# A change to a kernel

A Trainium2 kernel in raw Bass. Each change is traced through the code before it is run; then its result is given, and at the end why.

## The inputs

From the reference program:

~~~python
kernel_name = 'mk_macaron_d1_jaxref_r4_4761e6'
_drawn_inputs = setup_inputs
def setup_inputs(seed: int=0):
    np.random.seed(seed)
    _w = jnp.asarray
    def _L0_attn_setup():
        import jax, jax.numpy as jnp
        import numpy as np
        H = 256
        B_SZ = 4
        L = 512
        key = jax.random.key(seed)
        ks = jax.random.split(key, 7)
        s_in = 1.0 / np.sqrt(H)
        x = jax.random.normal(ks[0], (B_SZ, L, H), dtype=jnp.float32)
        W_proj = jax.random.uniform(ks[1], (4 * H, H), minval=-s_in, maxval=s_in, dtype=jnp.float32)
        W_delta = jax.random.uniform(ks[2], (H, H), minval=-s_in, maxval=s_in, dtype=jnp.float32)
        b_delta = jax.random.uniform(ks[3], (H,), minval=-s_in, maxval=s_in, dtype=jnp.float32)
        A = 0.02 * jax.random.normal(ks[4], (1, 1, H), dtype=jnp.float32)
        Bp = 0.02 * jax.random.normal(ks[5], (1, H, 1), dtype=jnp.float32)
        D = jnp.ones((1,), dtype=jnp.float32)
        return {'x': x, 'W_proj': W_proj, 'A': A, 'Bp': Bp, 'D': D, 'W_delta': W_delta, 'b_delta': b_delta}
    _L0_attn_in = _L0_attn_setup()
    def _L0_ffn_setup():
        import math
        import jax, jax.numpy as jnp
        import numpy as np
        CAPACITY_FACTOR = 1.25
        key = jax.random.key(seed)
        ks = jax.random.split(key, 5)
        B, S, H, F, E = (4, 1024, 256, 256, 32)
        scale_in = 1.0 / math.sqrt(H)
        scale_mid = 1.0 / math.sqrt(F)
        return {'x': jax.random.normal(ks[0], (B, S, H), dtype=jnp.float32), 'w_router': jax.random.normal(ks[1], (H, E), dtype=jnp.float32) * scale_in, 'w_gate': jax.random.normal(ks[2], (E, H, F), dtype=jnp.float32) * scale_in, 'w_up': jax.random.normal(ks[3], (E, H, F), dtype=jnp.float32) * scale_in, 'w_down': jax.random.normal(ks[4], (E, F, H), dtype=jnp.float32) * scale_mid}
    _L0_ffn_in = _L0_ffn_setup()
    _d = {'L0_attn_x': _L0_attn_in['x'], 'L0_attn_W_proj': _L0_attn_in['W_proj'], 'L0_attn_A': _L0_attn_in['A'], 'L0_attn_Bp': _L0_attn_in['Bp'], 'L0_attn_D': _L0_attn_in['D'], 'L0_attn_W_delta': _L0_attn_in['W_delta'], 'L0_attn_b_delta': _L0_attn_in['b_delta'], 'L0_ffn_w_router': _L0_ffn_in['w_router'], 'L0_ffn_w_gate': _L0_ffn_in['w_gate'], 'L0_ffn_w_up': _L0_ffn_in['w_up'], 'L0_ffn_w_down': _L0_ffn_in['w_down']}
    _x0 = _d['L0_attn_x']
    _d['L0_attn_x'] = jax.random.normal(jax.random.fold_in(jax.random.key(seed), 1), (8, 2048, 256), dtype=_x0.dtype)
    del _x0
    return _d
def setup_inputs(seed=0):
    import zlib
    import numpy as np
    out = dict(_drawn_inputs(seed))
    spreads = {}
    factors = {}
    for name, (base, spread) in spreads.items():
        noise = np.random.default_rng([zlib.crc32(name.encode()), seed]).standard_normal(out[name].shape)
        drawn = base * np.exp(spread * noise) if base else spread * noise
        out[name] = jnp.asarray(drawn.astype(out[name].dtype))
    for name, factor in factors.items():
        out[name] = (out[name] * factor).astype(out[name].dtype)
    return out
~~~

## The kernel

This version passes the check below. Parts that the changes do not touch are left out, as marked.

~~~python
from contextlib import ExitStack
import concourse.bass as bass
from concourse import mybir
ALU = mybir.AluOpType
ACT = mybir.ActivationFunctionType
AX = mybir.AxisListType.X
F32 = mybir.dt.float32
F32R = mybir.dt.float32r
BF16 = mybir.dt.bfloat16
U32 = mybir.dt.uint32
P = 128
H = 256
HC = H // P
E = 32
F = 256
BATCH, SEQ = 8, 2048
T = BATCH * SEQ
NT = T // P
TB = SEQ // P
CAP = -(-5 * T // (4 * E))
ET = CAP // P
DROP = E * CAP
CH = 2
NC = TB // CH
NU = BATCH * NC
CT = CH * P
EPS = 1e-5
# ... lines 28 to 32 left out
HX = H + 2
BIG = 3 << 20
XR, RR = 3, 4
NQ4 = NT // 4
PASSED = {}
def apart(eng):
    eng.sem_inc(PASSED[eng.engine], 1)
class Count:
    def __init__(self, sem, credit=0):
        self.sem, self.credit = sem, credit
    def at(self, n):
        assert n + self.credit >= 1
        return n + self.credit
    def grant(self, eng):
        eng.sem_inc(self.sem, self.credit)
class Links:
    def __init__(self, sem):
        self.sem, self.n = sem, 0
    def next(self):
        self.n += 1
        return self.n
def macaron(nc, x, w_proj0, w_delta_t, w_c, w_c_t, w_r_t, a_vec, b_vec, d_vec, b_delta,
            w_router, w_gate, w_up, w_down, c_f32, c_bf16, c_u32, out):
    with ExitStack() as ctx:
# ... lines 57 to 60 left out
        def sem(name):
            names[0] += 1
            return ctx.enter_context(nc.semaphore(f"{name}_{names[0]}"))
        def count(name, credit=0):
            return Count(sem(name), credit)
        for eng in (nc.vector, nc.scalar, nc.gpsimd):
            PASSED[eng.engine] = sem("passed")
        x1_rows = nc.dram_tensor("x1_rows", [T, HX], F32, kind="Internal").ap()
# ... lines 69 to 93 left out
        class Stream:
# ... lines 95 to 103 left out
            def pair(self, n):
                b = (n + 2 * self.first) // NC % XR
                return self.X[:, b, CH * n % TB:CH * n % TB + CH, 0:H]
            def tile(self, k):
                return self.X[:, (k + 4 * self.first) // TB % XR, k % TB, 0:H]
            def quarter(self, q, w):
                return self.X[:, (q + self.first) // 4 % XR, 4 * (q % 4):4 * (q % 4) + 4, 0:w]
            def moment(self, k, n, which):
                return self.X[:, (k + 4 * self.first) // TB % XR, k % TB:k % TB + n, H + which]
            def load(self, sp, q):
# ... lines 114 to 116 left out
                sp.dma_start(self.quarter(q, self.w_in), self.src[q]).then_inc(self.loaded[slot], 16)
            def arrived(self, eng, q):
                use, slot = divmod(q + self.first, self.SLOTS)
                eng.wait_ge(self.loaded[slot], 16 * (use + 1))
# ... lines 121 to 127 left out
        class Tail:
            def __init__(self, stack, tag, rows_ring, own, turn_banks, logit_banks, count_bank, raw_bank, spare_bank, groups, stream, slots):
                self.bt, self.bl, self.bc, self.br = turn_banks, logit_banks, count_bank, raw_bank
                self.banks = [spare_bank if lo else logit_banks[t % len(logit_banks)] for t, lo, hi in CHOICES]
                self.groups, self.stream, self.slots, self.xr = groups, stream, slots, rows_ring
                self.own = own
                self.group_of = [g for g, (lo, hi) in enumerate(groups) for _ in range(lo, hi)]
                s = lambda shape, dt=F32, name="r": sb(shape, dt, stack, name)
                gt = CH * max(hi - lo for lo, hi in groups)
                self.bs = s([P, 2, gt, 6])
                self.mv = s([P, 2, gt, 2])
                self.rb, self.nb, self.ve, self.mn = (s([P, RR, TB]) for _ in range(4))
                self.s1, self.s2 = s([P, RR, TB]), s([P, RR, TB])
                self.xn = s([P, rows_ring, TB, RW], F32, "xn")
                self.xt = s([P, 2, HC, 2 * CH, P])
                self.lt = s([P, 2, P])
                self.d = s([P, TB, E])
                self.cand = s([P, TB, E])
                self.oh = s([P, 2, E * (TB + 1)], BF16)
                self.sums = s([P, 2, E * (TB + 1)], BF16)
                self.small = s([P, 2, 9, TB])
                self.slot = s([P, rows_ring, TB], U32)
                self.stats_in = count(f"{tag}_bn")
                self.stats = count(f"{tag}_stats")
                self.rdone = count(f"{tag}_rstd", 2)
                self.scaled = count(f"{tag}_scaled")
# ... lines 154 to 160 stand in the diff
                self.turned = count(f"{tag}_turned")
                self.evac = count(f"{tag}_evac", 3)
                self.raw = count(f"{tag}_raw_logits", 2)
# ... lines 164 to 181 left out
            def rows(self, tile, c):
                n = CHOICES[c][2] - CHOICES[c][1] + 1
                return tile[:, c % 2, 0:E * n].rearrange("p (e t) -> p e t", t=n)
            def dve_stats(self, dve, n):
                lo = self.groups[self.group_of[n]][0]
                for j in range(CH):
                    ins = dve.bn_stats(self.bs[:, self.group_of[n] % 2, CH * (n - lo) + j, :],
                                       self.stream.tile(CH * n + j))
                ins.then_inc(self.stats_in.sem, 1)
            def dve_aggr(self, dve, g):
                lo, hi = self.groups[g]
                dve.wait_ge(self.rdone.sem, self.rdone.at(g - 1))
                dve.wait_ge(self.stats_in.sem, self.stats_in.at(hi))
                apart(dve)
# ... lines 196 to 200 left out
            def pool_rstd(self, pool, g):
                lo, hi = self.groups[g]
                t, r, n = lo // NC, lo // NC % RR, CH * (hi - lo)
                k = slice(CH * lo % TB, CH * lo % TB + n)
                if lo % NC == 0:
                    pool.wait_ge(self.ready.sem, self.ready.at(min(t - 3, BATCH - 2)))
# ... lines 207 to 209 left out
                apart(pool)
                links = self.pool_links
                nc.gpsimd.tensor_scalar(self.ve[:, r, k], self.mv[:, g % 2, 0:n, 1], EPS, None, ALU.add)
                nc.gpsimd.tensor_scalar(self.mn[:, r, k], self.mv[:, g % 2, 0:n, 0], -1.0, None,
                                        ALU.mult).then_inc(links.sem, 1)
                pool.wait_ge(links.sem, links.next())
                apart(pool)
                nc.gpsimd.tensor_tensor(self.rb[:, r, k], self.ve[:, r, k], NHALF[:, 0:n],
                                        ALU.pow).then_inc(links.sem, 1)
                pool.wait_ge(links.sem, links.next())
                apart(pool)
                nc.gpsimd.tensor_tensor(self.nb[:, r, k], self.mn[:, r, k], self.rb[:, r, k],
                                        ALU.mult).then_inc(self.rdone.sem, 1)
                nc.gpsimd.tensor_scalar(self.s1[:, r, k], self.rb[:, r, k], 0.5, 1.0, ALU.mult, ALU.add)
                pool.wait_ge(self.rdone.sem, self.rdone.at(g + 1))
                apart(pool)
                nc.gpsimd.tensor_scalar(self.s2[:, r, k], self.nb[:, r, k], 0.5, None,
                                        ALU.mult).then_inc(self.scaled.sem, 1)
            def dve_moments(self, dve, g):
                lo, hi = self.groups[g]
                r, n = lo // NC % RR, CH * (hi - lo)
                k = slice(CH * lo % TB, CH * lo % TB + n)
                if self.own and g - 2 < self.own:
                    dve.wait_ge(self.rdone.sem, self.rdone.at(g - 1))
                dve.wait_ge(self.stats_in.sem, self.stats_in.at(hi))
                apart(dve)
# ... lines 236 to 238 left out
                dve.wait_ge(self.aggregated.sem, self.aggregated.at(g - self.own + 1))
                dve.tensor_scalar(self.mn[:, r, k], self.mv[:, g % 2, 0:n, 0], -1.0, None, ALU.mult)
                dve.tensor_scalar(self.ve[:, r, k], self.mv[:, g % 2, 0:n, 1], EPS, None,
                                  ALU.add).then_inc(self.stats.sem, 1)
            def act_rstd(self, act, g):
                lo, hi = self.groups[g]
                t, r, n = lo // NC, lo // NC % RR, CH * (hi - lo)
                k = slice(CH * lo % TB, CH * lo % TB + n)
                if lo % NC == 0:
                    act.wait_ge(self.ready.sem, self.ready.at(min(t - 3, BATCH - 2)))
                act.wait_ge(self.stats.sem, self.stats.at(g + 1))
                if g - self.own >= 2:
                    act.wait_ge(self.powered.sem, self.powered.at(g - self.own - 1))
                apart(act)
                act.activation(self.ln[:, g % 2, 0:n], self.ve[:, r, k], ACT.Ln).then_inc(self.logged.sem, 1)
                act.wait_ge(self.logged.sem, self.logged.at(g - self.own + 1))
                act.activation(self.rb[:, r, k], self.ln[:, g % 2, 0:n], ACT.Exp, scale=-0.5).then_inc(self.powered.sem, 1)
            def dve_factors(self, dve, g):
                lo, hi = self.groups[g]
                t, r, n = lo // NC, lo // NC % RR, CH * (hi - lo)
                k = slice(CH * lo % TB, CH * lo % TB + n)
# ... lines 260 to 262 left out
                if self.own:
                    dve.wait_ge(self.rdone.sem, self.rdone.at(g))
                    dve.wait_ge(self.scaled.sem, self.scaled.at(g))
                dve.wait_ge(self.powered.sem, self.powered.at(g - self.own + 1))
# ... lines 267 to 284 stand in the diff
                pool.wait_ge(self.scaled.sem, self.scaled.at(self.group_of[n] + 1))
                apart(pool)
                for j in range(CH):
                    k = CH * n % TB + j
                    x_t = self.stream.tile(CH * n + j)
# ... lines 290 to 296 stand in the diff
                apart(pool)
# ... lines 298 to 304 stand in the diff
                    sp.wait_ge(self.scattered[k], 16 * TB * len(range(k, BATCH, self.xr)))
            def act_setup(self, act):
                self.evac.grant(act)
                self.kept.grant(act)
                self.normed.grant(act)
            def act_norm(self, act, n):
                t = n // NC
                if n % NC == 0 and t >= self.xr:
                    act.wait_ge(self.scattered[t % self.xr], 16 * TB * (t // self.xr))
                act.wait_ge(self.rdone.sem, self.rdone.at(self.group_of[n] + 1))
                apart(act)
                for j in range(CH):
                    k = CH * n % TB + j
                    ins = act.activation(self.xn[:, t % self.xr, k, 0:H], self.stream.tile(CH * n + j), ACT.Identity,
                                         bias=self.nb[:, t % RR, k:k + 1], scale=self.rb[:, t % RR, k:k + 1])
# ... lines 320 to 331 left out
            def act_base(self, act, n):
                t = n // NC
                if self.own:
                    act.wait_ge(self.based.sem, self.based.at(n))
                act.wait_ge(self.normed.sem, self.normed.at(n + 1))
                act.wait_ge(self.scaled.sem, self.scaled.at(self.group_of[n] + 1))
                apart(act)
                for j in range(CH):
                    k = CH * n % TB + j
                    x_t = self.stream.tile(CH * n + j)
                    ins = act.activation(x_t, x_t, ACT.Identity, bias=self.s2[:, t % RR, k:k + 1],
                                         scale=self.s1[:, t % RR, k:k + 1])
                ins.then_inc(self.based.sem, 1)
            def act_exp(self, act, c):
                n = CHOICES[c][2] - CHOICES[c][1]
                act.wait_ge(self.chosen.sem, self.chosen.at(c + 1))
                act.activation(self.d[:, 0:n], self.d[:, 0:n], ACT.Exp).then_inc(self.expd.sem, 1)
# ... lines 349 to 392 left out
            def dve_empty(self, dve):
# ... lines 394 to 396 left out
                dve.tensor_tensor(free, mid(PLACE, E), last(ps[:, self.bc, 0:E], ET), ALU.is_ge).then_inc(links.sem, 1)
                dve.wait_ge(links.sem, links.next())
                dve.tensor_scalar(free, free, float(BIG), None, ALU.mult).then_inc(links.sem, 1)
                dve.wait_ge(links.sem, links.next())
                dve.tensor_copy(EMPTY[:], free)
            def post(self, dve, c, step):
# ... lines 403 to 408 left out
                lg = ps[:, self.banks[c], :].rearrange("p (t e) -> p t e", e=E)[:, tiles]
                ct = ps[:, self.bc, 0:n * E].rearrange("p (e t) -> p e t", t=n)
                mx, rr, se, gt, ci, acc, t1, t2, std = (s[:, k, 0:n] for k in range(9))
                row = self.xn[:, t % self.xr, tiles]
                if step == 0:
                    dve.wait_ge(self.logits.sem, self.logits.at(NC // 2 * t + hi // CH // 2))
                    dve.reduce_max(mx, lg, AX).then_inc(links.sem, 1)
                    dve.wait_ge(links.sem, links.next())
                    dve.tensor_tensor(d, lg, last(mx, E), ALU.subtract).then_inc(self.shifted.sem, 1)
                if step == 1:
                    dve.wait_ge(self.shifted.sem, self.shifted.at(c + 1))
                    dve.scalar_tensor_tensor(cand, d, 0.0, mid(REV, n), ALU.is_ge,
                                             ALU.mult).then_inc(self.chosen.sem, 1)
                    dve.wait_ge(self.chosen.sem, self.chosen.at(c + 1))
                    dve.reduce_max(rr, cand, AX).then_inc(links.sem, 1)
                    dve.wait_ge(links.sem, links.next())
                    dve.tensor_tensor(oh[:, :, 1:], last(REV, n), mid(rr, E), ALU.is_equal).then_inc(self.hot.sem, 1)
# ... lines 426 to 428 left out
                if step == 2:
                    dve.wait_ge(self.hot.sem, self.hot.at(2 * c + 2))
                    dve.tensor_tensor_scan(sums.rearrange("p e t -> p (e t)"), FRESH[n][:], oh.rearrange("p e t -> p (e t)"),
                                           0.0, ALU.mult, ALU.add).then_inc(self.ohd.sem, 1)
                if step == 3:
                    dve.tensor_tensor(std, self.ve[:, t % RR, tiles], self.rb[:, t % RR, tiles], ALU.mult)
                    dve.tensor_scalar(row[:, :, R_B], self.mn[:, t % RR, tiles], -1.0, None, ALU.mult)
                    dve.tensor_copy(row[:, :, R_ID].bitcast(U32), TOK[:, TB * t + lo:TB * t + hi])
                if step == 4:
                    dve.wait_ge(self.expd.sem, self.expd.at(c + 1))
                    dve.reduce_sum(se, d, AX).then_inc(links.sem, 1)
                    dve.wait_ge(links.sem, links.next())
                    dve.tensor_scalar(row[:, :, R_A], std, 0.5, None, ALU.add)
                    dve.reciprocal(gt, se).then_inc(links.sem, 1)
                    dve.wait_ge(links.sem, links.next())
                if step == 5:
                    dve.wait_ge(self.cnt.sem, self.cnt.at(c + 1))
                    dve.tensor_tensor(counted, oh[:, :, 1:], ct, ALU.mult).then_inc(self.cread.sem, 1)
                    dve.wait_ge(self.cread.sem, self.cread.at(c + 1))
                    dve.reduce_sum(ci, counted.rearrange("p e t -> p t e"), AX).then_inc(links.sem, 1)
                    dve.wait_ge(links.sem, links.next())
                if step == 6:
                    dve.tensor_scalar(acc, ci, float(CAP), None, ALU.is_le)
                    dve.scalar_tensor_tensor(t1, rr, float(-CAP), ci, ALU.mult, ALU.add).then_inc(links.sem, 1)
                    dve.wait_ge(links.sem, links.next())
                    dve.scalar_tensor_tensor(t2, t1, float(DROP - 1 - BIG), acc, ALU.add, ALU.mult).then_inc(links.sem, 1)
                    dve.scalar_tensor_tensor(row[:, :, R_G], gt, 0.5, acc, ALU.mult, ALU.mult)
                    dve.wait_ge(links.sem, links.next())
                    dve.tensor_scalar(t1, t2, float(BIG), None, ALU.add).then_inc(links.sem, 1)
                    dve.wait_ge(links.sem, links.next())
# ... lines 459 to 465 stand in the diff
        ET_ROWS = "(e k p) d -> e p k d"
        GR = 3
        XG = sb([P, GR, ET, RW], name="xg")
        xg_in = [sem(f"e_xg_in{r}") for r in range(GR)]
        xg_first = sem("e_xg_first_tiles")
        def first_rows(sp, slots, e):
            rows = slots.rearrange(ET_ROWS, p=P, k=ET)
            sp.dma_start(XG[:, e % GR, 0:2], rows[e % E, :, 0:2]).then_inc(xg_first, 16)
            sp.dma_start(XG[:, e % GR, 2:ET], rows[e % E, :, 2:ET]).then_inc(xg_in[e % GR], 16)
# ... lines 475 to 481 stand in the diff
        CHOICES = ([(t, 0, TB) for t in range(BATCH - 2)] + [(BATCH - 2, 0, TB // 2), (BATCH - 2, TB // 2, TB)]
                   + [(BATCH - 1, 0, TB // 2), (BATCH - 1, TB // 2, 3 * TB // 4), (BATCH - 1, 3 * TB // 4, TB)])
        FRESH = {n: sb([P, E * (n + 1)], BF16, name="fresh") for n in sorted({hi - lo for t, lo, hi in CHOICES})}
        s_fresh = sem("fresh")
        def choices(S, at):
            return [c for c, (t, lo, hi) in enumerate(CHOICES) if NC * t + at - (TB - hi) // CH == S]
        def choice_of(n):
            return next(c for c, (t, lo, hi) in enumerate(CHOICES) if NC * t + lo // CH <= n < NC * t + hi // CH)
        def batches(S, at):
            return [t for t in range(BATCH) if NC * t + at == S]
        def route():
            with ExitStack() as st:
                stream = Stream(0, x, x1_rows)
                groups = []
                for t in range(BATCH):
                    w = 2 if t in (0, BATCH - 1) else 4
                    groups += [(NC * t + lo, NC * t + lo + w) for lo in range(0, NC, w)]
                tail = Tail(st, "p1", 4, 0, (0, 1, 5), (2, 3), 4, 6, 7, groups, stream, slots1)
                POST, SCATTER, BASE = 8, 13, 3
                PARTS = [(0, 1, 3, 4) if t < BATCH - 1 else (0, 1, 2, 3) for t, lo, hi in CHOICES]
                GAP = 10
                def place(n):
                    return n if n < 3 * NC else n + GAP
                def put(S, lag):
                    return [n for n in (S - lag, S - lag - GAP) if 0 <= n < NU and place(n) + lag == S]
                def chosen(S, lag):
                    return [c for c, (t, lo, hi) in enumerate(CHOICES) if place(NC * t + hi // CH - 1) + lag == S]
                lead = [min(6, 2 + lo // 2) for lo, hi in groups]
                s_const = sem("const_in")
                s_w = sem("w_in")
# ... lines 512 to 517 left out
                def _(sp):
                    stream.load(sp, 0)
                    stream.load(sp, 1)
                    sp.dma_start(CF[:], c_f32).then_inc(s_const, 16)
                    stream.load(sp, 2)
                    stream.load(sp, 3)
# ... lines 524 to 526 left out
                    for k, w in enumerate((w_proj0, w_delta_t, w_r_t)):
# ... lines 528 to 530 left out
                    stream.load(sp, 4)
                    stream.load(sp, 5)
                    for n in range(NFILL):
                        fill(sp, 0, slots1, n)
# ... lines 535 to 540 stand in the diff
                    for dst, src in ((WC, w_c), (WCT, w_c_t)):
                        sp.dma_start(dst[:], src.rearrange("(a p) e -> p a e", p=P)).then_inc(s_att, 16)
                    for k, v in enumerate((a_vec, b_vec, b_delta)):
                        sp.dma_start(VEC[:, k, :], v).then_inc(s_att, 16)
                    first_weights(sp, 0)
                    stream.all_stored(sp)
                    tail.all_scattered(sp)
                    first_rows(sp, slots1, 0)
# ... lines 549 to 554 stand in the diff
                        for u in reversed(range(NC)):
                            for c in chosen(S, SCATTER + u):
                                t, lo, hi = CHOICES[c]
# ... lines 558 to 564 stand in the diff
                    tail.based.grant(act)
                    nc.scalar.preload_act_table_set("natural_log_exp_and_others")
                    for S in range(-2, NU + GAP + 22):
                        for g, (lo, hi) in enumerate(groups):
                            if place(lo) + max(-3, 1 - lead[g]) == S:
# ... lines 570 to 582 left out
                def _(dve):
# ... lines 584 to 591 left out
                    for S in range(-2, NU + GAP + 22):
                        for q in (3, 2, 1, 0):
                            for c in [c for c in range(len(CHOICES)) if c in chosen(S, POST + PARTS[c][q])]:
                                for part in ((0,), (1, 2), (3, 4), (5, 6))[q]:
                                    tail.post(dve, c, part)
                        for g, (lo, hi) in enumerate(groups):
                            if place(lo) + max(-1, 2 - lead[g]) == S:
                                tail.dve_factors(dve, g)
                        for g, (lo, hi) in enumerate(groups):
                            if place(lo) - lead[g] == S:
                                for n in range(lo, hi):
                                    if n % 2 == 0:
# ... lines 604 to 609 stand in the diff
                            dve.tensor_copy(WT[:], ps[:, 7, :].rearrange("p (a b) -> p a b", a=2)).then_inc(s_prepd, 1)
                            dve.tensor_scalar(WIN[:, 4:6, :], WIN[:, 4:6, :], DV[:, 0:1], None,
                                              ALU.mult).then_inc(s_prepd, 1)
                            dve.wait_ge(s_prepd, 2)
# ... lines 614 to 645 left out
        YR = 3
        y_out = [sem(f"e_y_out{r}") for r in range(YR)]
        whi = count("e_whi")
        wlo = count("e_wlo", 1)
# ... lines 650 to 664 left out
        def experts(turn, slots, rows):
            with ExitStack() as st:
                first, end = turn * E, turn * E + E
# ... lines 668 to 672 left out
                YS = sb([P, YR, ET, (HX, H)[turn]], F32, st, "ys")
                BSE = sb([P, 2, ET, 6], F32, st, "bse")
                ID = sb([P, 2, ET], U32, st, "id")
                OIDX = sb([P, YR, ET], U32, st, "oidx")
                block = st.enter_context(nc.Block())
                widths = [min(2, ET - 2 * q) * P for q in range(NQ)]
                @block.sync
# ... lines 680 to 688 stand in the diff
                            sp.wait_ge(based.sem, based.at(e - GR + 1))
                            sp.wait_ge(ysum.sem, ysum.at(NQ * (e - GR + 1)))
                        sp.dma_start(XG[:, e % GR], slot_rows[e % E]).then_inc(xg_in[e % GR], 16)
# ... lines 692 to 700 left out
                    for k in range(YR):
                        sp.wait_ge(y_out[k], 16 * ET * len(range(k, end, YR)))
                    if turn == 0:
                        for q in range(2):
# ... lines 705 to 710 stand in the diff
                            if turn == 1:
                                pool.wait_ge(ysum.sem, ysum.at(NQ * e + q + 1))
                            apart(pool)
                            for k in range(2 * q, 2 * q + widths[q] // P):
                                if turn == 0:
                                    pool.wait_ge(row_done.sem, row_done.at(ET * e + k + 1))
                                    apart(pool)
                                if k >= 2 and e + 1 < end:
# ... lines 719 to 733 stand in the diff
                        act.wait_ge(turned.sem, turned.at(NQ * e + q + 1))
                        if q == 0:
                            act.wait_ge(gu.sem, gu.at(4 * e))
# ... lines 737 to 744 left out
                    def base(e):
# ... lines 746 to 748 left out
                        if e >= YR:
                            act.wait_ge(y_out[e % YR], 16 * ET * (e // YR))
                        apart(act)
                        for k in range(ET):
                            ins = act.activation(YS[:, e % YR, k, 0:H], XG[:, e % GR, k, 0:H], ACT.Identity,
                                                 bias=XG[:, e % GR, k, R_B:R_B + 1], scale=XG[:, e % GR, k, R_A:R_A + 1])
# ... lines 755 to 779 left out
                def _(dve):
                    if turn == 0:
                        for c in (wlo, xlo, hm, hlo, ysum):
                            c.grant(dve)
                    def split_w(e, k):
                        dve.wait_ge(whi.sem, whi.at(3 * e + k + 1))
                        w = slice(2 * k, 2 * k + 2)
                        dve.tensor_tensor(WS[:, e % 2, 1, w], WRAW[:, w], WS[:, e % 2, 0, w].bitcast(F32),
                                          ALU.subtract).then_inc(wlo.sem, 1)
# ... lines 789 to 800 left out
                    def out_index(e):
# ... lines 802 to 804 left out
                        if e >= YR:
                            dve.wait_ge(y_out[e % YR], 16 * ET * (e // YR))
# ... lines 807 to 823 left out
                    def moments(e, lo, hi):
                        dve.wait_ge(ysum.sem, ysum.at(NQ * e + (hi - 1) // 2 + 1))
                        for k in range(lo, hi):
                            dve.bn_stats(BSE[:, e % 2, k, :], YS[:, e % YR, k, 0:H]).then_inc(row_bn.sem, 1)
                        for k in range(lo, hi):
                            dve.wait_ge(row_bn.sem, row_bn.at(ET * e + k + 1))
                            dve.bn_aggr(YS[:, e % YR, k, H:HX], BSE[:, e % 2, k, :]).then_inc(row_done.sem, 1)
# ... lines 831 to 835 left out
                    for e in range(first, end):
                        more = e + 1 < end
                        for m in range(4):
                            dve.wait_ge(silu.sem, silu.at(4 * e + m + 1))
                            dve.wait_ge(hlo.sem, hlo.at(4 * e + m - 1))
                            dve.tensor_tensor(HF[:, m % 2, :], ps[:, 3 + 2 * (m % 2), 0:SL], SG[:, m % 2, :],
                                              ALU.mult).then_inc(hm.sem, 1)
# ... lines 843 to 863 left out
                def _(pe):
# ... lines 865 to 890 left out
                    for e in range(first, end):
                        more = e + 1 < end
                        r = e % 2
                        pe.wait_ge(wlo.sem, wlo.at(3 * e + 2))
# ... lines 895 to 907 left out
                        pe.wait_ge(wlo.sem, wlo.at(3 * e + 3))
# ... lines 909 to 920 left out
        def attention():
            with ExitStack() as st:
                BG, BX, BY, BC = 0, 1, 3, 7
                BZ = (2, 6)
                stream = stream2
                groups = [(2 * q, 2 * q + 2) for q in range(NQ4)]
                tail = Tail(st, "p3", XR, len(groups) - NC // 2, (4,), (5,), BC, BC, BG, groups, stream, slots2)
                s = lambda shape, dt=F32, name="a": sb(shape, dt, st, name)
                A1, B1, BD, NBD, ABD = (VEC[:, k, :] for k in range(5))
                RA, NA, VEA, MNA = (s([P, 2, TB]) for _ in range(4))
                XA = s([P, TB, H + 1])
# ... lines 932 to 937 left out
                LB = s([P, 2, 2, HC])
                NG = H + 1 + P + 1
                GS = s([P, NG])
# ... lines 941 to 948 stand in the diff
                gram_read = count("a_gram_read")
                sums_done = count("a_sums")
                sums_read = count("a_sums_read", 1)
# ... lines 952 to 973 left out
                SPREAD = [t < BATCH - 3 for t, lo, hi in CHOICES]
                POST_AT = [(15, 16, 17, 19, 20, 20, 21) if wide else (15, 16, 16, 17, 17, 19, 19) if t < BATCH - 2
                           else (15, 16, 16, 17, 17, 17, 17) for wide, (t, lo, hi) in zip(SPREAD, CHOICES)]
                COUNT_AT = [19 if t < BATCH - 2 else 17 for t, lo, hi in CHOICES]
# ... lines 978 to 982 left out
                def at(S, lag):
                    return [S - lag] if 0 <= S - lag < NU else []
                @block.sync
                def _(sp):
                    for q in range(2, 4 * XR):
                        stream.load(sp, q)
                    for q in range(NQ4):
                        stream.store(sp, q, tail.based)
                        if q >= 1 and q - 1 + 4 * XR < NQ4:
                            stream.load(sp, q - 1 + 4 * XR)
                    first_weights(sp, E)
                    stream.all_stored(sp)
                    tail.all_scattered(sp)
                    first_rows(sp, slots2, E)
                @block.gpsimd
# ... lines 998 to 1008 stand in the diff
                        k, n = slice(lo % TB, lo % TB + hi - lo), hi - lo
                        nc.gpsimd.tensor_scalar(VEA[:, r, k], stream.moment(lo, n, 1), EPS, None, ALU.add)
                        nc.gpsimd.tensor_scalar(MNA[:, r, k], stream.moment(lo, n, 0), -1.0, None,
                                                ALU.mult).then_inc(a_links.sem, 1)
                        pool.wait_ge(a_links.sem, a_links.next())
                        apart(pool)
                        nc.gpsimd.tensor_tensor(RA[:, r, k], VEA[:, r, k], NHALF[:, 0:1].to_broadcast([P, n]),
                                                ALU.pow).then_inc(a_links.sem, 1)
                        pool.wait_ge(a_links.sem, a_links.next())
                        apart(pool)
                        nc.gpsimd.tensor_tensor(NA[:, r, k], MNA[:, r, k], RA[:, r, k],
                                                ALU.mult).then_inc(rstd.sem, 1)
                    for S in range(FIRST, LAST + NC):
                        for n in at(S, RES + 1):
                            if n % 2 == 1 and n // 2 < tail.own:
                                tail.pool_rstd(pool, n // 2)
                        for g, (lo, hi, step) in enumerate(roots):
                            if step == S:
                                a_rstd(g)
# ... lines 1028 to 1034 stand in the diff
                @block.scalar
                def _(act):
                    tail.act_setup(act)
                    normed.grant(act)
                    da_done.grant(act)
# ... lines 1040 to 1050 stand in the diff
                            ins = act.activation(XA[:, k, 0:H], stream.tile(CH * n + j), ACT.Identity,
                                                 bias=NA[:, a % 2, k:k + 1], scale=RA[:, a % 2, k:k + 1])
                        ins.then_inc(normed.sem, 1)
                    def x_hi(n):
# ... lines 1055 to 1057 left out
                    def softplus(n):
# ... lines 1059 to 1065 left out
                        act.wait_ge(log_links.sem, log_links.next())
                        act.activation(AB[:, n % 2], AB[:, n % 2], ACT.Exp, scale=-1.0).then_inc(log_links.sem, 1)
                        act.wait_ge(log_links.sem, log_links.next())
                        act.activation(AB[:, n % 2], AB[:, n % 2], ACT.Ln, bias=1.0).then_inc(log_done.sem, 1)
                    def size_bias(a):
                        act.wait_ge(sized.sem, sized.at(a + 1))
                        apart(act)
                        act.activation(LB[:, a % 2, 0, :], UV[:, a % 2, 4, :], ACT.Ln).then_inc(size_links.sem, 1)
                        act.wait_ge(size_links.sem, size_links.next())
# ... lines 1075 to 1078 left out
                    def d_a(n):
# ... lines 1080 to 1084 left out
                        for h in range(HC):
                            ins = act.activation(YT[:, n % 2, h, :], AB[:, n % 2, h, :], ACT.Exp,
                                                 bias=LB[:, a % 2, 1, h:h + 1], scale=A1[:, h:h + 1])
                        ins.then_inc(da_done.sem, 1)
                    for S in range(FIRST, LAST):
                        for n in at(S, RES + 1):
                            if n % 2 == 1 and n // 2 >= tail.own:
# ... lines 1092 to 1114 left out
                def _(dve):
                    for c in (sums_read, x_lo_done, softplus_done, scanned, x_added):
                        c.grant(dve)
                    tail.dve_setup(dve)
                    dve.memset(XA[:, :, H:H + 1], 1.0)
                    dve.wait_ge(s_att, 80)
# ... lines 1121 to 1126 stand in the diff
                    def a_factors(a):
                        dve.wait_ge(sums_done.sem, sums_done.at(a + 1))
                        dve.wait_ge(residual_done.sem, residual_done.at(NC * (a - 1)) if a >= 1 else 1)
# ... lines 1130 to 1132 left out
                        for n, (l, r) in enumerate(((WC[:, 0, :], GS[:, 0:H]), (WC[:, 1, 0:P], sums[:, 0:P]),
                                                    (WC[:, 1, P:H], GS[:, H + 1:H + 1 + P]))):
                            o = (0, H, H + P)[n]
                            ins = dve.tensor_tensor_reduce(out=scratch[:, o:o + l.shape[1]], in0=l, in1=r, scale=1.0,
                                                           scalar=0.0, op0=ALU.mult, op1=ALU.add,
                                                           accum_out=uv[:, 2 + n // 2, n % 2:n % 2 + 1])
                        ins.then_inc(f_links.sem, 1)
                        dve.wait_ge(f_links.sem, f_links.next())
                        dve.tensor_tensor(uv[:, 2, 1:2], uv[:, 2, 1:2], uv[:, 3, 0:1], ALU.add).then_inc(f_links.sem, 1)
                        dve.wait_ge(f_links.sem, f_links.next())
                        dve.tensor_tensor(uv[:, 0, :], uv[:, 2, :], B1, ALU.mult)
                        dve.tensor_tensor(uv[:, 1, :], sums[:, P:P + HC], B1, ALU.mult).then_inc(sums_read.sem, 1)
                        dve.wait_ge(sums_read.sem, sums_read.at(a + 1))
                        dve.scalar_tensor_tensor(uv[:, 2, :], uv[:, 0, :], -1.0, uv[:, 0, :], ALU.mult, ALU.max)
                        dve.tensor_scalar(uv[:, 5, :], uv[:, 0, :], 0.0, 2.0, ALU.is_ge, ALU.mult).then_inc(f_links.sem, 1)
                        dve.wait_ge(f_links.sem, f_links.next())
                        dve.tensor_scalar(uv[:, 4, :], uv[:, 2, :], TINY, None, ALU.max).then_inc(sized.sem, 1)
                        dve.tensor_scalar(uv[:, 6, :], uv[:, 5, :], -1.0, None, ALU.add).then_inc(f_links.sem, 1)
                        dve.wait_ge(f_links.sem, f_links.next())
                        dve.tensor_tensor(uv[:, 3, :], uv[:, 1, :], uv[:, 6, :], ALU.mult).then_inc(f_links.sem, 1)
                        for h in range(HC):
                            ins = dve.tensor_scalar(DIAG[:, a % 2, h, :], IDENT, uv[:, 6, h:h + 1], None, ALU.mult)
                        ins.then_inc(diag.sem, 1)
                        dve.wait_ge(f_links.sem, f_links.next())
# ... lines 1157 to 1161 left out
                    def softplus(n):
                        dve.wait_ge(log_done.sem, log_done.at(n + 1))
                        for h in range(HC):
                            ins = dve.scalar_tensor_tensor(AB[:, n % 2, h, :], ps[:, BZ[n % 2], h * CT:(h + 1) * CT],
                                                           NBD[:, h:h + 1], AB[:, n % 2, h, :], ALU.max, ALU.add)
                        ins.then_inc(softplus_done.sem, 1)
                    def scan(n):
# ... lines 1169 to 1172 left out
                        for h in range(HC):
                            start = 0.0 if n % NC == 0 else CC[:, 1 - n % 2, h, CT - 1:CT]
                            ins = dve.tensor_tensor_scan(CC[:, n % 2, h, :], BD[:, h:h + 1].to_broadcast([P, CT]),
                                                         AB[:, n % 2, h, :], start, ALU.add, ALU.add)
# ... lines 1177 to 1186 left out
                    def x_new(n):
                        dve.wait_ge(residual_done.sem, residual_done.at(n + 1))
                        x_t = stream.pair(n)
                        dve.tensor_tensor(x_t, x_t, ps[:, BY, :].rearrange("p (a b) -> p a b", a=CH), ALU.add).then_inc(x_added.sem, 1)
# ... lines 1191 to 1229 left out
                def _(pe):
# ... lines 1231 to 1293 left out
                    def counts(S, wide):
                        for c in parts(S, COUNT_AT):
                            if SPREAD[c] == wide:
                                pe.wait_ge(sums_read.sem, sums_read.at(min(CHOICES[c][0] + 3, BATCH)))
# ... lines 1298 to 1366 left out
~~~

## The check

Each version is built for the chip and then run in the instruction-level simulator with its race detector on. The run must end, and the outputs must be finite and agree with the reference within bounds. A version can fail by a data race, a semaphore race, a deadlock, NaN or inf, wrong values, a read of memory that it has not written, or a refusal by the build. The simulator fills memory that was never written with NaN and refuses most reads of bytes that still belong to an earlier tile.

## Change 1, to the kernel above

~~~diff
--- before.py
+++ after.py
@@ -154,7 +154,8 @@
                 self.aggregated = count(f"{tag}_moments")
                 self.logged = count(f"{tag}_variance_log")
                 self.powered = count(f"{tag}_power")
-                self.widened = count(f"{tag}_base_moments")
+                self.widened = count(f"{tag}_factor_squared")
+                self.noted = count(f"{tag}_base_moments")
                 self.ln = s([P, 2, gt])
                 self.normed = count(f"{tag}_normed", 3 * NC + 1)
                 self.based = count(f"{tag}_based", 3 * NC + 1)
@@ -267,18 +268,20 @@
                 apart(dve)
                 dve.tensor_tensor(self.nb[:, r, k], self.mn[:, r, k], self.rb[:, r, k],
                                   ALU.mult).then_inc(self.rdone.sem, 1)
-                ins = dve.tensor_scalar(self.s1[:, r, k], self.rb[:, r, k], 0.5, 1.0, ALU.mult, ALU.add)
-                if not self.own:
-                    ins.then_inc(self.widened.sem, 1)
-                    mean, var = (self.stream.moment(CH * lo, n, w) for w in range(2))
-                    dve.tensor_scalar(mean, self.mn[:, r, k], -1.0, None, ALU.mult)
-                    dve.wait_ge(self.widened.sem, self.widened.at(2 * g + 1))
-                    dve.tensor_tensor(var, self.s1[:, r, k], self.s1[:, r, k], ALU.mult).then_inc(self.widened.sem, 1)
-                    dve.wait_ge(self.widened.sem, self.widened.at(2 * g + 2))
-                    dve.scalar_tensor_tensor(var, self.ve[:, r, k], -EPS, var, ALU.add, ALU.mult)
+                dve.tensor_scalar(self.s1[:, r, k], self.rb[:, r, k], 0.5, 1.0, ALU.mult, ALU.add)
                 dve.wait_ge(self.rdone.sem, self.rdone.at(g + 1))
                 dve.tensor_scalar(self.s2[:, r, k], self.nb[:, r, k], 0.5, None,
                                   ALU.mult).then_inc(self.scaled.sem, 1)
+            def dve_note(self, dve, g):
+                lo, hi = self.groups[g]
+                r, n = lo // NC % RR, CH * (hi - lo)
+                k = slice(CH * lo % TB, CH * lo % TB + n)
+                mean, var = (self.stream.moment(CH * lo, n, w) for w in range(2))
+                dve.wait_ge(self.scaled.sem, self.scaled.at(g + 1))
+                dve.tensor_tensor(var, self.s1[:, r, k], self.s1[:, r, k], ALU.mult).then_inc(self.widened.sem, 1)
+                dve.tensor_scalar(mean, self.mn[:, r, k], -1.0, None, ALU.mult)
+                dve.wait_ge(self.widened.sem, self.widened.at(g + 1))
+                dve.scalar_tensor_tensor(var, self.ve[:, r, k], -EPS, var, ALU.add, ALU.mult).then_inc(self.noted.sem, 1)
             def pool_base(self, pool, n):
                 t = n // NC
                 pool.wait_ge(self.normed.sem, self.normed.at(n + 1))
@@ -290,7 +293,7 @@
                     ins = nc.gpsimd.tensor_scalar(x_t, x_t, self.s1[:, t % RR, k:k + 1], self.s2[:, t % RR, k:k + 1],
                                                   ALU.mult, ALU.add)
                 ins.then_inc(self.based.sem, 1)
-            def pool_scatter(self, pool, c, u):
+            def pool_scatter(self, pool, c, u, bound):
                 t, lo, hi = CHOICES[c]
                 tiles = (lo + 2 * u, lo + 2 * u + 1)
                 pool.wait_ge(self.ready.sem, self.ready.at(c + 1))
@@ -298,7 +301,7 @@
                 for k in tiles:
                     nc.gpsimd.indirect_dma_start(
                         out=self.slots, out_offset=bass.IndirectOffsetOnAxis(ap=self.slot[:, t % self.xr, k:k + 1], axis=0),
-                        in_=self.xn[:, t % self.xr, k, :], in_offset=None, bounds_check=DROP - 1, oob_is_err=False,
+                        in_=self.xn[:, t % self.xr, k, :], in_offset=None, bounds_check=bound, oob_is_err=False,
                     ).then_inc(self.scattered[t % self.xr], 16)
             def all_scattered(self, sp):
                 for k in range(self.xr):
@@ -459,7 +462,7 @@
                     dve.tensor_copy(self.slot[:, t % self.xr, tiles], t1).then_inc(self.ready.sem, 1)
         WRAW = sb([P, 6, F], name="wraw")
         w_views = [w.rearrange("e (a p) f -> e p a f", p=P) for w in (w_gate, w_up, w_down)]
-        w_in = sem("e_w_in")
+        w_in = [sem(f"e_w_in{k}") for k in range(3)]
         WC, WCT = sb([P, HC, H], name="wc"), sb([P, HC, H], name="wct")
         VEC = sb([P, 6, HC], name="vec")
         s_att = sem("p3_w_in")
@@ -475,7 +478,7 @@
             sp.dma_start(XG[:, (e + 1) % GR], rows[(e + 1) % E]).then_inc(xg_in[(e + 1) % GR], 16)
         def first_weights(sp, e):
             for k, v in enumerate(w_views):
-                sp.dma_start(WRAW[:, 2 * k:2 * k + 2, :], v[e % E]).then_inc(w_in, 16)
+                sp.dma_start(WRAW[:, 2 * k:2 * k + 2, :], v[e % E]).then_inc(w_in[k], 16)
         def fill(sp, k, slots, n):
             rows = slots.rearrange("(n p k) d -> n p (k d)", p=P, k=FR)
             sp.dma_start(rows[n], ZERO[:]).then_inc(filled[k], 16)
@@ -535,6 +538,7 @@
                         if n % 3 != 1 and 6 + n * 2 // 3 < 4 * XR:
                             stream.load(sp, 6 + n * 2 // 3)
                     for q in range(NQ4):
+                        sp.wait_ge(tail.noted.sem, tail.noted.at(tail.group_of[2 * q + 1] + 1))
                         stream.store(sp, q, tail.based)
                         if q >= 2 and q - 2 + 4 * XR < NQ4:
                             stream.load(sp, q - 2 + 4 * XR)
@@ -549,6 +553,7 @@
                 @block.gpsimd
                 def _(pool):
                     nc.gpsimd.memset(ZERO[:], 0.0).then_inc(zeroed, 1)
+                    bound = pool.to_reg(DROP - 1)
                     pool.wait_ge(s_const, 64)
                     pool.wait_ge(filled[0], 16 * NFILL)
                     for S in range(SCATTER, NU + GAP + SCATTER + NC):
@@ -558,7 +563,7 @@
                                 if 2 * u < hi - lo:
                                     p = NC * t + lo // CH + u
                                     pool.wait_ge(tail.evac.sem, tail.evac.at(min(p + 18, NU)))
-                                    tail.pool_scatter(pool, c, u)
+                                    tail.pool_scatter(pool, c, u, bound)
                 @block.scalar
                 def _(act):
                     tail.act_setup(act)
@@ -604,6 +609,9 @@
                                         stream.arrived(dve, n // 2)
                                     tail.dve_stats(dve, n)
                                 tail.dve_moments(dve, g)
+                        for g, (lo, hi) in enumerate(groups):
+                            if place(lo) + max(-1, 2 - lead[g]) == S:
+                                tail.dve_note(dve, g)
                         if S == 5:
                             dve.wait_ge(s_const, 64)
                             dve.wait_ge(s_prep, 1)
@@ -680,9 +688,9 @@
                 def _(sp):
                     slot_rows = slots.rearrange("(e k p) d -> e p k d", p=P, k=ET)
                     def weights(e):
-                        sp.wait_ge(wlo.sem, wlo.at(3 * e))
                         for k, v in enumerate(w_views):
-                            sp.dma_start(WRAW[:, 2 * k:2 * k + 2, :], v[e % E]).then_inc(w_in, 16)
+                            sp.wait_ge(wlo.sem, wlo.at(3 * e - 2 + k))
+                            sp.dma_start(WRAW[:, 2 * k:2 * k + 2, :], v[e % E]).then_inc(w_in[k], 16)
                     def slots_in(e):
                         if e >= GR:
                             sp.wait_ge(turned.sem, turned.at(NQ * (e - GR + 1)))
@@ -705,6 +713,7 @@
                             stream2.load(sp, q)
                 @block.gpsimd
                 def _(pool):
+                    bound = pool.to_reg(T - 1)
                     def scatter(e):
                         pool.wait_ge(oidx.sem, oidx.at(e + 1))
                         for q in range(NQ):
@@ -719,15 +728,15 @@
                                     pool.wait_ge(gu.sem, gu.at(4 * e + 4 + k - 1))
                                 nc.gpsimd.indirect_dma_start(
                                     out=rows, out_offset=bass.IndirectOffsetOnAxis(ap=OIDX[:, e % YR, k:k + 1], axis=0),
-                                    in_=YS[:, e % YR, k, :], in_offset=None, bounds_check=T - 1, oob_is_err=False,
+                                    in_=YS[:, e % YR, k, :], in_offset=None, bounds_check=bound, oob_is_err=False,
                                 ).then_inc(y_out[e % YR], 16)
                     for e in range(first, end):
                         scatter(e)
                 @block.scalar
                 def _(act):
                     def split_w(e, k):
+                        act.wait_ge(w_in[k], 16 * (e + 1))
                         if k == 0:
-                            act.wait_ge(w_in, e * 48 + 48)
                             act.wait_ge(yd.sem, yd.at(NQ * (e - 1)))
                         act.copy(WS[:, e % 2, 0, 2 * k:2 * k + 2], WRAW[:, 2 * k:2 * k + 2]).then_inc(whi.sem, 1)
                     def x_hi(e, q):
@@ -941,8 +950,11 @@
                 UV = s([P, 2, 7, HC])
                 s_set = sem("p3_setup")
                 rstd = count("a_rstd")
-                roots = [(lo, hi, -9) for lo, hi in ((0, 4), (4, TB))]
-                roots += [(TB * a + lo, TB * a + lo + TB // 2, NC * a + at) for a in range(1, BATCH)
+                first_ready = count("a_first_moments")
+                first_log = count("a_first_log")
+                first_root = count("a_first_root")
+                first_rstd = count("a_first_factors")
+                roots = [(TB * a + lo, TB * a + lo + TB // 2, NC * a + at) for a in range(1, BATCH)
                           for lo, at in ((0, -9), (TB // 2, -6))]
                 normed = count("a_normed", NC + 1)
                 gram_done = count("a_gram")
@@ -998,11 +1010,14 @@
                 def _(pool):
                     tail.pool_setup(pool)
                     tail.based.grant(pool)
+                    bound = pool.to_reg(DROP - 1)
                     def a_rstd(g):
                         lo, hi, step = roots[g]
                         a, r = lo // TB, lo // TB % 2
                         if a >= 2:
                             pool.wait_ge(normed.sem, normed.at(NC * (a - 1)))
+                        else:
+                            pool.wait_ge(first_root.sem, first_root.at(2))
                         for q in range(lo // 4, hi // 4):
                             stream.arrived(pool, q)
                         apart(pool)
@@ -1028,7 +1043,7 @@
                         for u in reversed(range(NC)):
                             for c in parts(S, pairs_at(u)):
                                 if 2 * u < CHOICES[c][2] - CHOICES[c][1]:
-                                    tail.pool_scatter(pool, c, u)
+                                    tail.pool_scatter(pool, c, u, bound)
                         for n in at(S, BASE_AT):
                             if n < NU - NC:
                                 tail.pool_base(pool, n)
@@ -1040,11 +1055,22 @@
                     nc.scalar.preload_act_table_set("natural_log_exp_and_others")
                     act.wait_ge(s_att, 80)
                     act.wait_ge(s_set, 2)
+                    def a_root(g):
+                        k = slice(TB // 2 * g, TB // 2 * (g + 1))
+                        act.wait_ge(first_ready.sem, first_ready.at(g + 1))
+                        act.activation(RA[:, 1, k], VEA[:, 0, k], ACT.Ln).then_inc(first_log.sem, 1)
+                        act.wait_ge(first_log.sem, first_log.at(g + 1))
+                        act.activation(RA[:, 0, k], RA[:, 1, k], ACT.Exp, scale=-0.5).then_inc(first_root.sem, 1)
+                    for g in range(2):
+                        a_root(g)
                     def a_norm(n):
                         a, c = n // NC, n % NC
                         if a >= 1:
                             act.wait_ge(b_turned.sem, b_turned.at(n - NC + 1))
-                        act.wait_ge(rstd.sem, rstd.at(next(g for g, part in enumerate(roots) if CH * n < part[1]) + 1))
+                        if a == 0:
+                            act.wait_ge(first_rstd.sem, first_rstd.at(CH * n // (TB // 2) + 1))
+                        else:
+                            act.wait_ge(rstd.sem, rstd.at(next(g for g, part in enumerate(roots) if CH * n < part[1]) + 1))
                         apart(act)
                         for j in range(CH):
                             k = CH * c + j
@@ -1121,6 +1147,15 @@
                     dve.tensor_scalar(NBD, BD, -1.0, None, ALU.mult).then_inc(s_set, 1)
                     dve.tensor_tensor(ABD, A1, BD, ALU.mult).then_inc(s_set, 1)
                     dve.wait_ge(s_set, 2)
+                    for g in range(2):
+                        k, n = slice(TB // 2 * g, TB // 2 * (g + 1)), TB // 2
+                        for q in range(2 * g, 2 * g + 2):
+                            stream.arrived(dve, q)
+                        dve.tensor_scalar(VEA[:, 0, k], stream.moment(n * g, n, 1), EPS, None, ALU.add).then_inc(first_ready.sem, 1)
+                        dve.tensor_scalar(MNA[:, 0, k], stream.moment(n * g, n, 0), -1.0, None, ALU.mult)
+                        dve.wait_ge(first_root.sem, first_root.at(g + 1))
+                        apart(dve)
+                        dve.tensor_tensor(NA[:, 0, k], MNA[:, 0, k], RA[:, 0, k], ALU.mult).then_inc(first_rstd.sem, 1)
                     def a_sums(a):
                         dve.wait_ge(gram_done.sem, gram_done.at(NC * a + NC))
                         dve.tensor_copy(GS[:], ps[:, BG, 0:NG]).then_inc(gram_read.sem, 1)
~~~

### Trace

1. Hunks in the diff's order.
- Tail counts: `widened` is renamed in meaning, and `noted` is added.
- `dve_factors` loses the moment block. New `dve_note` writes `stream.moment(..., 0)` and `(..., 1)`, increments `widened` once, then `noted`.
- `pool_scatter` takes `bound`. The scatter's `bounds_check` becomes a register.
- `w_in` becomes three semaphores, and `first_weights` increments `w_in[k]`.
- Route SP: a wait on `noted` before each store. Route Pool: `to_reg(DROP - 1)`. Route DVE: a `dve_note` loop late in each S.
- Experts: `weights(e)` waits on `wlo` per k; Pool gets `to_reg(T - 1)`; ACT `split_w` waits on `w_in[k]`.
- Attention: four counts are added and `roots` loses its two batch-0 entries. Pool `a_rstd` waits on `first_root` for a=1. ACT gains `a_root` and `a_norm` branches on a. DVE gains a two-trip loop over `VEA`, `MNA`, `NA`.

2. `dve_note`: are s1, ve and mn complete? It waits `self.scaled.at(g + 1)`. In the route phase the `scaled` increment sits on the s2 write, issued after s1 on the same engine. The Trainium skill states that VectorE's queue is strict FIFO, so completion of s2 covers s1. mn and ve come from `dve_moments`, where `stats` is on the last of the two; that was waited through ACT's powers before `rdone`. Then var = s1*s1 increments `widened`, and the wait `widened.at(g + 1)` is on that same operation. One increment per group gives g+1, so no credit is missing.

3. The moved moment writes against the store. Old order: the writes came before `scaled`, so `based` covered them. Now the store could run early, were it not for `sp.wait_ge(tail.noted.sem, tail.noted.at(tail.group_of[2 * q + 1] + 1))`. Quarter q holds pairs 2q and 2q+1. Groups start even and are 2 or 4 pairs wide, so one group holds both. For q=0 the wait is group 0, value 1; for q=4 pair 9 lies in the first 4-wide group; for the last q=31, pair 63 lies in the last group. The mean write precedes the `noted` operation on DVE. The order is closed.

4. Can that wait form a cycle? `load(q + 10)` follows store q on SP. For q=2 the load is quarter 12, pairs 24 and 25, whose statistics run at place(24) - 6 = 28. The note for pair 5 has group lo=4, lead 4, so S = 4 + max(-1, -2) = 3. The note is far earlier in DVE's program, and `dve_note` waits only on DVE's own `scaled`. No cycle follows.

5. Weights. `wlo` has credit 1; the split of (e-1, k) is completion 3(e-1)+k+1 = 3e-2+k. For e=1: k=0 waits for completion 1, k=1 for 2, k=2 for 3. Each slice is therefore released by the split that reads it, and that split waited on `whi`, so ACT's read is behind it too. Each `w_in[k]` receives 16 per expert: expert e waits 16*(e+1), with e=0 fed by `first_weights(sp, 0)`, e=32 by `first_weights(sp, E)`. At e=63 the wait is 1024. The next increment on a semaphore is issued only after the split that followed ACT's wait, so two increments cannot share one wait. The last `wlo` wait, 3e, equals the old one, so SP waits for no more than before.

6. The bounds registers. The value is DROP - 1 or T - 1 as before, created once per Pool block. Whether the builder takes a register there is not stated by the Trainium skill. The printed lines show no contradiction. Eight more semaphores are added, and the total cannot be formed because many lines are left out.

7. Attention indices. DVE trip g=0 covers tiles 0..7 and awaits quarters 0, 1; g=1 covers tiles 8..15 and awaits 2, 3. `a_norm(n)` waits `CH * n // 8 + 1`: n=0..3 gives 1, n=4..7 gives 2. For n=8, CH*n = 16 < 24, so roots index 0 and rstd value 1, which is right for the shortened list. FIRST is defined in lines left out.

8. RA[:, 1] as scratch. ACT writes Ln there and reads it in Exp; Pool writes it for a=1. `pool.wait_ge(first_root.sem, first_root.at(2))` comes after both Exps. For a=2, Pool overwrites VEA, MNA, RA, NA of row 0 after `normed.at(8)`; those norms waited for `first_rstd` 1 and 2, so DVE's reads are behind them. This closes.

9. Deadlock in the new prologue. DVE increments `first_ready` to 1, ACT produces `first_root` 1, DVE proceeds to trip 1, `first_ready` 2, `first_root` 2. ACT's earlier wait `s_set` 2 is met by increments DVE makes before the loop. It runs through.

10. Same-engine dependence inside the DVE loop. The order is: `VEA ... .then_inc(first_ready.sem, 1)`; then `dve.tensor_scalar(MNA[:, 0, k], ..., -1.0, None, ALU.mult)` with no increment; then the wait `first_root.at(g + 1)`; `apart(dve)`; then `NA = MNA * RA`. What proves that MNA has landed? The chain behind `first_root` is Exp, Ln, `first_ready`, and the VEA operation. VEA was issued before MNA, so its completion says nothing about MNA.

11. Could `apart` serve? It is a bare `eng.sem_inc` on PASSED, and none of the printed lines waits on that semaphore. The Trainium skill says a sequencer-only increment waits for earlier instructions to be dispatched, not completed, and the VectorE text says the drain does not make a same-engine read-after-write safe without a semaphore. It reports that one intervening DVE operation removed the stale read; here only sequencer instructions lie between.

12. Does any other line order it? Compare `dve_moments`: mn is written first and `stats` rides on the later ve, so the wait there covers both. Pool's `a_rstd` puts the increment on MNA, the second operation. Here it is on the first. On trip g=0, `first_root` 1 depends on VEA's first half only; MNA's first half is read with no ordering. On g=1 the same happens for tiles 8..15; the first `NA` increment, `first_rstd`, is not awaited by DVE and also precedes that MNA write. In practice ACT's two activations take longer than the small MNA write, so the values would usually be right, but nothing orders the pair.

13. Ranking. The route note and the weight split close. The unordered write and read of `MNA[:, 0, k]` on VectorE is present on every schedule, at the start of attention, and depends only on printed lines. Values would likely come out right, so a race report is the expected first failure, provided the detector follows same-engine dependences, as the kernel's many self-waits indicate. Forecast: data race.

Verdict before the run: it fails with a data race (chance of passing: 17 in 100).

### Result

The version failed with a data race.

~~~text
RaceCondition: Single-core race (core 0)
READ(a_192) without proper synchronization with prior op WRITE(a_192) which is DVE instruction #1660, but this READ is only synchronized with DVE instructions through #1659.
Prior Instruction I-14855 : DVE TensorScalarPtr out=[dt.float32@a_192_set:[[32, 128], [1, 8]]] in=[dt.float32@x_14_set+8512:[[12384, 128], [258, 8]], -1] op0=AluOpType.mult reverse0=False op1=AluOpType.bypass reverse1=False apply_transpose=False is_tensor_scalar_addr=False is_scalar_tensor_tensor=False is_tensor_tensor_scan=False negate_second_output=False 
Current Instruction I-14858 : DVE TensorTensor out=[dt.float32@a_190_set:[[32, 128], [1, 8]]] in=[dt.float32@a_192_set:[[32, 128], [1, 8]], dt.float32@a_189_set:[[32, 128], [1, 8]]] op=AluOpType.mult  update:S[a_first_factors_206]++1
~~~

## Trying a fix

Steps 10 and 12 already found this fault: a_192 is `MNA`, written by I-14855, DVE #1660, and read by I-14858, the `NA` product into a_190. The wait `first_root.at(g + 1)` covers DVE only through #1659, the `VEA` operation that carries `first_ready`. The increment belongs on the `MNA` write.

~~~diff
--- before.py
+++ after.py
@@ -1152,6 +1152,6 @@
                         for q in range(2 * g, 2 * g + 2):
                             stream.arrived(dve, q)
-                        dve.tensor_scalar(VEA[:, 0, k], stream.moment(n * g, n, 1), EPS, None, ALU.add).then_inc(first_ready.sem, 1)
-                        dve.tensor_scalar(MNA[:, 0, k], stream.moment(n * g, n, 0), -1.0, None, ALU.mult)
+                        dve.tensor_scalar(VEA[:, 0, k], stream.moment(n * g, n, 1), EPS, None, ALU.add)
+                        dve.tensor_scalar(MNA[:, 0, k], stream.moment(n * g, n, 0), -1.0, None, ALU.mult).then_inc(first_ready.sem, 1)
                         dve.wait_ge(first_root.sem, first_root.at(g + 1))
                         apart(dve)
~~~

With `first_ready` on the later `MNA` operation, ACT's wait covers `VEA` through VectorE's order, and `first_root` then returns an ordering that includes `MNA`. The count still rises once per trip, so no wait value changes and no cycle appears. No space or semaphore is added. The remaining risk is a later fault that this early race hid, in attention or the second expert turn, perhaps involving left-out lines; a pass is likelier than not. Chance of passing: 80 in 100.

The patched version passed the check.

The run confirms that one moved increment is enough for the check; the patched version was not run on a chip. The patch cures the fault: ACT's reply now orders both writes, and the order is real. It gives up only the overlap of the `MNA` write with ACT's Ln. A separate count on `MNA`, awaited by DVE before `NA`, would keep that overlap. The other hunks were not tested alone.

## Why change 1 failed

The deciding rule: a read on VectorE must be ordered behind the instruction that produced its data, and a wait proves only the instructions up to the one whose increment it descends from. The Trainium skill's VectorE page says that the drain between operations is no substitute. Before the change, Pool's `a_rstd` made the batch-0 factors and awaited an `a_links` increment carried by its `MNA` write.

On a chip, not run: two activations separate write and read, so stale data is unlikely, but no page guarantees it, and the page warns of stale reads where no DVE instruction intervenes.

The trace in hindsight. The forecast was right, and step 10 decided it with "VEA was issued before MNA, so its completion says nothing about MNA". Step 11 rightly rules out `apart`, and step 12 rightly finds the slip on both trips. The failing run stopped at its first report.

Step 4 is false in "`dve_note` waits only on DVE's own `scaled`": it also waits on `self.widened.at(g + 1)`. That increment is also DVE's, made just before, so no cycle follows.

Recounts hold: 3e-2+k in step 5, 1024 at e=63, eight semaphores in step 6, 24 in step 7. Step 6 left the register operand open; the failing run got past the build, and the patched version passed with it. Step 7 left FIRST unseen. The trace named no second fault, and the patched version showed none.

To carry over. When another engine's reply is all that gates a read, check that the increment starting that reply sits on the last write the read needs, or on a later compute instruction or explicit drain of the same engine. Otherwise the read needs a wait of its own that covers that write, or an explicit drain between the two.
